# A change to a kernel

A Trainium2 kernel in raw Bass. Each change is traced through the code before it is run; then its result is given, and at the end why.

## The inputs

From the reference program:

~~~python
kernel_name = 'mk_adaln_attn_ffn_d2_seqx_r4_5018b5'
~~~

The reference program's inputs, by name, type and shape:

~~~text
x: float32 [8, 256, 256]
cond_1024: float32 [8, 256]
L0_cond_Wx: float32 [256, 1024]
L0_cond_Wh: float32 [256, 1024]
L0_cond_b: float32 [1024]
L0_attn_Wq: float32 [256, 256]
L0_attn_Wk: float32 [256, 256]
L0_attn_Wv: float32 [256, 256]
L0_attn_Wo: float32 [256, 256]
L0_cond2_Wx: float32 [256, 256]
L0_cond2_Wh: float32 [256, 256]
L0_cond2_b: float32 [256]
L0_ffn_Wm: float32 [256, 256]
L0_ffn_bm: float32 [256]
L0_ffn_expert_emb: float32 [32, 16]
L0_ffn_W1: float32 [16, 32, 128]
L0_ffn_b1: float32 [16, 128]
L0_ffn_W2: float32 [16, 128, 32]
L0_ffn_b2: float32 [16, 32]
L0_ffn_Wo: float32 [256, 256]
L0_ffn_bo: float32 [256]
L1_cond_Wx: float32 [256, 1024]
L1_cond_Wh: float32 [256, 1024]
L1_cond_b: float32 [1024]
L1_attn_Wq: float32 [256, 256]
L1_attn_bq: float32 [256]
L1_attn_Wk: float32 [256, 256]
L1_attn_bk: float32 [256]
L1_attn_Wv: float32 [256, 2048]
L1_attn_bv: float32 [2048]
L1_attn_gamma: float32 [256]
L1_attn_beta: float32 [256]
L1_cond2_W_z: float32 [256, 256]
L1_cond2_U_z: float32 [256, 256]
L1_cond2_C_z: float32 [256, 256]
L1_cond2_b_z: float32 [256]
L1_cond2_W_r: float32 [256, 256]
L1_cond2_U_r: float32 [256, 256]
L1_cond2_C_r: float32 [256, 256]
L1_cond2_b_r: float32 [256]
L1_cond2_W: float32 [256, 256]
L1_cond2_U: float32 [256, 256]
L1_cond2_C: float32 [256, 256]
L1_cond2_b: float32 [256]
L1_ffn_Wg: float32 [8, 256]
L1_ffn_routing_bias: float32 [8]
L1_ffn_W1: float32 [8, 682, 256]
L1_ffn_W2: float32 [8, 682, 256]
L1_ffn_W3: float32 [8, 256, 682]
L1_ffn_Ws1: float32 [682, 256]
L1_ffn_Ws2: float32 [682, 256]
L1_ffn_Ws3: float32 [256, 682]
~~~

## The kernel

This version passes the check below. Parts that the changes do not touch are left out, as marked.

~~~python
from contextlib import ExitStack
import numpy as np
import concourse.bass as bass
from concourse import mybir
F32 = mybir.dt.float32
F16 = mybir.dt.float16
U32 = mybir.dt.uint32
ALU = mybir.AluOpType
ACT = mybir.ActivationFunctionType
AX_X = mybir.AxisListType.X
P = 128
B = 8
T = 256
D = 256
KT = D // P
C = 16
CW = C * B
HALF = CW // 2
NCH = T // C
LAG = 4
NI = NCH + LAG
S = 64.0
G4 = 4 * D
HD = 32
# ... lines 25 to 30 stand in the diff
def z_use(slot, second):
    return slot + sum(1 for m in MISC if m < slot) + (1 if second and slot in MISC else 0)
Z_USES = z_use(C, False)
def at(i, per, k):
    return (i + 1) * per + k
def split_matmul(pe, out, w, x, start, last=False):
    ins = None
    for k in range(KT):
        for wp, xp in ((0, 0), (1, 0), (0, 1)):
            ins = pe.matmul(out, w[wp](k), x[xp](k), start=start, stop=last and k == KT - 1 and xp == 1,
# ... lines 41 to 47 stand in the diff
        def sem(name):
            return ctx.enter_context(nc.semaphore(name))
# ... lines 50 to 54 left out
        w1s = sb("w1s", [P, E1, P], F16)
        es = sb("es", [P, E1], F16)
# ... lines 57 to 67 left out
        iota = sb("iota", [P, E1])
# ... lines 69 to 87 left out
        x_h, x_l = tile("x_h"), tile("x_l")
# ... lines 89 to 91 left out
        x2, x2_h, x2_l = tile("x2", F32), tile("x2_h"), tile("x2_l")
# ... lines 93 to 97 left out
        den, num = tile("den", F32), tile("num", F32)
        dmx, rcd, att = tile("dmx", F32), tile("rcd", F32), tile("att", F32)
# ... lines 100 to 103 left out
        lg = sb("lg", [P, NH, E1])
        m8 = sb("m8", [P, NH, 8])
        i8 = sb("i8", [P, NH, 8], U32)
        idf = sb("idf", [P, NH, 2])
        rt = sb("rt", [P, 8, NH, E1])
        sm = sb("sm", [P, 2, NH])
        wts = sb("wts", [P, NH, E1])
# ... lines 111 to 129 left out
        with ExitStack() as st:
# ... lines 131 to 153 left out
            cleared = st.enter_context(nc.semaphore("cleared"))
# ... lines 155 to 191 left out
            def _(sp):
                for dst, src in loads[0::2]:
                    sp.dma_start(dst, src).then_inc(loaded, 16)
                for dst, src in consts:
                    sp.dma_start(dst, src).then_inc(loaded_const, 16)
                sp.wait_ge(row_done, 5)
                sp.dma_start(brow[1:2, :], s_bl[0:1, :]).then_inc(row_sent, 16)
                sp.wait_ge(row_sent, 16)
                sp.wait_ge(loaded_const, 16 * len(consts))
            @block.scalar
            def _(act):
                for dst, src in loads[1::2]:
                    act.dma_start(dst, src).then_inc(loaded, 16)
                act.wait_ge(loaded, 16 * len(loads))
                for src, hi, _lo, f in jobs():
                    act.activation(hi, src, ACT.Copy, scale=f).then_inc(hi_done, 1)
                for a, b, f in bias_jobs():
                    act.activation(brow[0:1, a:b], s_b[0:1, a:b], ACT.Copy, scale=f).then_inc(hi_done, 1)
# ... lines 210 to 241 left out
            def _(pool):
# ... lines 243 to 245 left out
                pool.memset(wts[:, :, :], 0.0).then_inc(cleared, 1)
# ... lines 247 to 251 left out
                pool.memset(xs[:, :, :], 0.0).then_inc(xs_cleared, 1)
# ... lines 253 to 256 left out
        a_pe, a_act, a_part, a_cell, a_tanh = (sem("a_" + n) for n in ("pe", "act", "part", "cell", "tanh"))
        e_pe, e_act, e_part, e_cell, e_tanh = (sem("e_" + n) for n in ("pe", "act", "part", "cell", "tanh"))
        a_hi, a_h32, a_lo = (sem("a_" + n) for n in ("hi", "h32", "lo"))
        e_hi, e_h32, e_lo = (sem("e_" + n) for n in ("hi", "h32", "lo"))
        c_pe, c_hi, c_32, c_lo = (sem("c_" + n) for n in ("pe", "hi", "32", "lo"))
        x_split, ac_copied, cc_copied, c_reset, e_reset = (
            sem(n) for n in ("x_split", "ac_copied", "cc_copied", "c_reset", "e_reset"))
        z_full, z_free, xy_full = sem("z_full"), sem("z_free"), sem("xy_full")
        g_hi, g_32, g_lo = sem("g_hi"), sem("g_32"), sem("g_lo")
        acc_done = sem("acc_done")
        prod_done, s_read, b_fin, x1_done, x1_split, x1_kept = (
            sem(n) for n in ("prod_done", "s_read", "b_fin", "x1_done", "x1_split", "x1_kept"))
# ... lines 269 to 283 stand in the diff
                out = bank[half][:, :, m, :]
                pe.matmul(out, bias(name + "_b", m), ones2[0:2, 0:HALF], start=first, stop=False,
                          skip_group_check=True)
                first = False
                last = split_matmul(pe, out, wh(name + "_wx", m), cols(xh, xl, half * HALF, (half + 1) * HALF), False)
            return last
        def project_c(pe):
            for m in range(KT):
                pe.matmul(g_c[:, :, m, :], bias("c_b", m), ones2[0:2, 0:CW], start=(m == 0), stop=False,
                          skip_group_check=True)
# ... lines 294 to 299 stand in the diff
            @block.vector
            def _(dve):
                first = xs[:, :, LAG * CW:(LAG + 1) * CW]
                dve.tensor_copy(x_h[:, :, :], first).then_inc(x_first, 1)
                dve.wait_ge(x_first, 1)
                dve.tensor_tensor(x_l[:, :, :], first, x_h[:, :, :], ALU.subtract).then_inc(x_first, 1)
            @block.tensor
            def _(pe):
                pe.wait_ge(x_first, 2)
                project_half(pe, "a", g_a, 0, x_h, x_l)
                project_half(pe, "e", g_e, 0, x2_h, x2_l)
                project_c(pe)
                for h in range(2):
                    pe.matmul(xy[h][:, :], w1s[:, 0, :], tst[:, 0:512], start=True, stop=True)
                pe.matmul(z[:, :], w1s[:, 0, :], tst[:, 0:512], start=True, stop=True).then_inc(primed, 1)
            @block.sync
# ... lines 316 to 321 stand in the diff
            with sp.Fori(0, NI) as i:
                sp.wait_ge(z_free, at(i, Z_USES, z_use(9, False) + 1))
                for r, part in enumerate((tk_h, tk_h, tk_l, tk_l)):
# ... lines 325 to 330 stand in the diff
                prev = (slot - 1) % C * B
                out = bank[slot // 8]
# ... lines 333 to 344 left out
                last.then_inc(done, 1)
# ... lines 346 to 476 left out
        def _(act):
# ... lines 478 to 503 left out
            with act.Fori(0, NI) as i:
                for slot in range(C):
# ... lines 506 to 521 left out
                    if slot == 12:
                        act.wait_ge(route, at(i, ROUTE, NH + 1))
                        act.activation(rt[:, 1, :, :], rt[:, 0, :, :], ACT.Tanh, scale=0.5).then_inc(route_t, 1)
        @block.gpsimd
        def _(pool):
            with pool.Fori(0, NI) as i:
                for slot in range(C):
                    b = slot % 2
                    if 1 <= slot <= 4:
                        p = slot - 1
                        m, s0 = p // 2, (p % 2) * HALF
                        if p == 0:
                            pool.wait_ge(z_free, at(i, Z_USES, 1))
                        q3 = qk[:, 0, m, s0:s0 + HALF].rearrange("p (t l) -> p t l", l=B)
                        k3 = qk[:, 1, m, s0:s0 + HALF].rearrange("p (t l) -> p t l", l=B)
                        pool.tensor_tensor(prod[:, p, :].rearrange("p (t l m) -> p t l m", l=B, m=B),
                                           q3.unsqueeze(3).to_broadcast([P, 8, B, B]),
                                           k3.unsqueeze(2).to_broadcast([P, 8, B, B]),
                                           ALU.mult).then_inc(prod_done, 1)
                    for h in range(2):
# ... lines 542 to 544 left out
                        pool.tensor_tensor(hm_l[:, b, r], hm32[:, b, r], hm_h[:, b, r],
                                           ALU.subtract).then_inc(g_lo, 1)
# ... lines 547 to 555 stand in the diff
                dve.wait_ge(act_sem, at(i, C, slot + 1))
                dve.scalar_tensor_tensor(out=pt[:, 0, :], in0=g[:, 16:32], scalar=1.0, in1=c[:, :], op0=ALU.add,
                                         op1=ALU.mult).then_inc(part, 1)
                dve.scalar_tensor_tensor(out=pt[:, 1, :], in0=g[:, 0:16], scalar=1.0, in1=g[:, 48:64], op0=ALU.add,
                                         op1=ALU.mult).then_inc(part, 1)
                dve.wait_ge(part, at(i, 32, 2 * slot + 2))
                dve.scalar_tensor_tensor(out=c[:, :], in0=pt[:, 0, :], scalar=0.5, in1=pt[:, 1, :], op0=ALU.mult,
                                         op1=ALU.add).then_inc(cell_sem, 1)
            def state(i, slot, g, tc, f, hh, hl, tanh_sem, hi_sem, h32_sem, lo_sem):
# ... lines 565 to 574 left out
                dve.tensor_tensor(hl[:, :, r], f3, hh[:, :, r], ALU.subtract).then_inc(lo_sem, 1)
            def combine(i, slot):
# ... lines 577 to 581 left out
                dve.wait_ge(acc_done, at(i, E1, slot))
                if e == 0:
                    dve.wait_ge(route, at(i, ROUTE, ROUTE))
                dve.tensor_tensor(tmp[:, slot % 2, :, :], zz, w, ALU.mult).then_inc(z_free, 1)
                dve.wait_ge(z_free, at(i, Z_USES, z_use(slot, False)))
                if e == 0:
                    dve.tensor_copy(a3, tmp[:, slot % 2, :, :]).then_inc(acc_done, 1)
                else:
                    dve.tensor_tensor(a3, a3, tmp[:, slot % 2, :, :], ALU.add).then_inc(acc_done, 1)
            def scores(i, slot):
                def z_wait():
                    dve.wait_ge(z_full, at(i, Z_USES, z_use(slot, False) + 1))
                z_read = at(i, Z_USES, z_use(slot, False) + 1)
                if 2 <= slot <= 5:
                    p = slot - 2
                    m, s0 = p // 2, (p % 2) * HALF
                    b = p % 2
                    z_wait()
                    dve.tensor_tensor(sw[:, b, :].rearrange("p (t c) -> p t c", c=B * B),
                                      z[:, :].rearrange("p (t c) -> p t c", c=B * B),
                                      wcos[:, :].unsqueeze(1).to_broadcast([P, 8, B * B]), ALU.mult).then_inc(z_free, 1)
# ... lines 603 to 609 stand in the diff
                    b = p % 2
                    v3 = vv[:, m, s0:s0 + HALF].rearrange("p (t l) -> p t l", l=B)
# ... lines 612 to 624 stand in the diff
                z_read = at(i, Z_USES, z_use(slot, False) + 1)
                if slot == 6:
                    dve.wait_ge(s_read, at(i, 20, 20))
                    dve.tensor_tensor(att[:, :, :], num[:, :, :], rcd[:, :, :], ALU.mult).then_inc(b_fin, 1)
# ... lines 629 to 631 left out
                    dve.tensor_tensor(at_l[:, :, :], att[:, :, :], at_h[:, :, :], ALU.subtract).then_inc(b_fin, 1)
                elif slot == 7:
                    z_wait()
                    dve.wait_ge(x1_kept, at(i, 1, 0))
                    dve.scalar_tensor_tensor(out=x1[:, :, :], in0=z[:, 0:KT * CW].rearrange("p (k n) -> p k n", n=CW),
                                             scalar=1.0 / S, in1=xs[:, :, bass.ds((i + (LAG - 1)) * CW, CW)],
                                             op0=ALU.mult, op1=ALU.add).then_inc(x1_done, 1)
                    dve.wait_ge(x1_done, at(i, 1, 1))
# ... lines 640 to 650 stand in the diff
                    dve.tensor_scalar(tk_h[:, :, :], z3, 1.0 / S, None, ALU.mult).then_inc(tk_split, 1)
                    dve.wait_ge(tk_split, at(i, 1, 1))
                    dve.scalar_tensor_tensor(out=tk_l[:, :, :], in0=z3, scalar=1.0 / S, in1=tk_h[:, :, :], op0=ALU.mult,
                                             op1=ALU.subtract).then_inc(z_free, 1)
                elif slot == 11:
                    dve.wait_ge(tokens_in, at(i, TIN, TIN))
                    dve.wait_ge(xy_full, at(i, 32, 2 * slot))
                    z_wait()
                    dve.tensor_scalar(lg[:, :, :].rearrange("p h e -> p (h e)"), z[:, 0:NH * E1], 1.0 / S, None,
# ... lines 660 to 679 stand in the diff
                    dve.tensor_scalar(om_h[:, :, :], z3, 1.0 / S, None, ALU.mult).then_inc(om_split, 1)
# ... lines 681 to 712 stand in the diff
                    dve.wait_ge(x2_done, at(i, 1, 1))
                    dve.tensor_copy(x2_h[:, :, :], x2[:, :, :]).then_inc(z_free, 1)
                    dve.wait_ge(z_free, z_read)
                    dve.tensor_tensor(x2_l[:, :, :], x2[:, :, :], x2_h[:, :, :], ALU.subtract).then_inc(x2_split, 1)
            with dve.Fori(0, NI) as i:
# ... lines 718 to 727 stand in the diff
                        dve.tensor_copy(ac_h[:, :, :], a_hh[:, :, :]).then_inc(ac_copied, 1)
                        dve.tensor_copy(ac_l[:, :, :], a_hl[:, :, :]).then_inc(ac_copied, 1)
# ... lines 730 to 742 stand in the diff
                        dve.tensor_copy(cc_l[:, :, :], c_hl[:, :, :]).then_inc(cc_copied, 1)
                        dve.wait_ge(cc_copied, at(i, 2, 2))
                        for j, hist in enumerate((c_hh, c_hl)):
                            dve.tensor_scalar(rst[:, j, :].rearrange("p (k b) -> p k b", b=B), hist[:, :, CW - B:CW],
                                              keep[:, 0, bass.ds(i, 1)], None, ALU.mult).then_inc(c_reset, 1)
                        dve.wait_ge(c_reset, at(i, 4, 2))
                        for j, hist in enumerate((c_hh, c_hl)):
                            dve.scalar_tensor_tensor(out=hist[:, :, CW - B:CW], in0=h0c[:, j], scalar=keep[:, 1, bass.ds(i, 1)],
                                                     in1=rst[:, j, :].rearrange("p (k b) -> p k b", b=B), op0=ALU.mult,
                                                     op1=ALU.add).then_inc(c_reset, 1)
                    if slot == 15:
                        dve.wait_ge(e_lo, at(i, C, C))
                        dve.tensor_tensor(hs1[:, :, bass.ds(i * CW, CW)], e_hh[:, :, :], e_hl[:, :, :],
                                          ALU.add).then_inc(e_reset, 1)
# ... lines 757 to 761 left out
                        for j, hist in enumerate((e_hh, e_hl)):
                            dve.scalar_tensor_tensor(out=hist[:, :, CW - B:CW], in0=h0e[:, j],
                                                     scalar=keep[:, 3, bass.ds(i, 1)],
                                                     in1=rst[:, 2 + j, :].rearrange("p (k b) -> p k b", b=B),
                                                     op0=ALU.mult, op1=ALU.add).then_inc(e_reset, 1)
# ... lines 767 to 773 left out
def layernorm(nc, hs1, mean_w, gamma, beta, mean, var):
    W = 512
    with ExitStack() as ctx:
        def sb(name, shape, dt=F32):
            return ctx.enter_context(nc.sbuf_tensor(name, shape, dt))
        def sem(name):
            return ctx.enter_context(nc.semaphore(name))
# ... lines 781 to 789 left out
            def _(sp):
                for s, n in per:
                    sp.sem_inc(s, n)
        with nc.Block() as block:
            @block.tensor
            def _(pe):
                with pe.Fori(0, T * B // W) as j:
                    x = hs1[:, :, bass.ds(j * W + LAG * CW, W)]
                    pe.wait_ge(kept, at(j, 4, 0))
                    for k in range(KT):
                        last = pe.matmul(mean[:, :], mean_w[:, :], x[:, k, :], start=(k == 0), stop=(k == KT - 1))
                    last.then_inc(mean_pe, 1)
                    pe.wait_ge(sq_ready, at(j, 1, 1))
                    for k in range(KT):
                        last = pe.matmul(var[:, :], mean_w[:, :], sq[:, k, :], start=(k == 0), stop=(k == KT - 1))
                    last.then_inc(var_pe, 1)
            @block.scalar
            def _(act):
                act.activation(first_root[:, :], mean_w[:, 0:1], ACT.Sqrt)
                with act.Fori(0, T * B // W) as j:
                    act.wait_ge(d_ready, at(j, 1, 1))
                    act.activation(sq[:, :, :], dd[:, :, :], ACT.Square).then_inc(sq_ready, 1)
                    act.wait_ge(steps, at(j, NST, 1))
                    act.activation(root[:, :], va[:, :], ACT.Sqrt).then_inc(root_ready, 1)
            @block.vector
            def _(dve):
                with dve.Fori(0, T * B // W) as j:
                    x = hs1[:, :, bass.ds(j * W + LAG * CW, W)]
                    dve.wait_ge(mean_pe, at(j, 1, 1))
                    dve.tensor_tensor(dd[:, :, :], x, mean[:, :].unsqueeze(1).to_broadcast([P, KT, W]),
                                      ALU.subtract).then_inc(d_ready, 1)
                    dve.wait_ge(var_pe, at(j, 1, 1))
                    dve.tensor_scalar(va[:, :], var[:, :], 4 * LN_EPS, None, ALU.add).then_inc(steps, 1)
                    dve.wait_ge(root_ready, at(j, 1, 1))
                    dve.reciprocal(y[:, :], root[:, :]).then_inc(steps, 1)
# ... lines 825 to 830 left out
                    dve.scalar_tensor_tensor(out=rstd[:, :], in0=vy[:, :], scalar=1.5, in1=y[:, :], op0=ALU.add,
# ... lines 832 to 835 left out
                                                 in1=rstd[:, :], op0=ALU.mult, op1=ALU.mult).then_inc(kept, 1)
# ... lines 837 to 843 stand in the diff
        def sem(name):
            return ctx.enter_context(nc.semaphore(name))
# ... lines 846 to 865 left out
        with ExitStack() as st:
# ... lines 867 to 888 left out
            def _(sp):
                for dst, src in loads:
                    sp.dma_start(dst, src).then_inc(loaded, 16)
                sp.wait_ge(lo_done, len(jobs))
                sp.dma_start(brow[1:2, :], s_bl[0:1, :]).then_inc(row_sent, 16)
                sp.wait_ge(row_sent, 16)
            @block.scalar
            def _(act):
                act.wait_ge(loaded, 16 * len(loads))
                act.wait_ge(v_sum, KT + 1)
                for src, hi, _lo in jobs:
                    act.activation(hi, src, ACT.Copy, scale=S).then_inc(hi_done, 1)
            @block.vector
            def _(dve):
# ... lines 903 to 913 left out
                dve.tensor_reduce(s_b[0:1, 2 * D:3 * D], s_b8[0:1, :, :], AX_X, ALU.add).then_inc(v_sum, 1)
                for n, (src, hi, lo) in enumerate(jobs):
                    dve.wait_ge(hi_done, n + 1)
                    dve.scalar_tensor_tensor(out=lo, in0=src, scalar=S, in1=hi, op0=ALU.mult,
                                             op1=ALU.subtract).then_inc(lo_done, 1)
        layernorm(nc, hs1, mean_w, gamma, beta, *(b[:, :, :].rearrange("p s n -> p (s n)") for b in (pq, pk)))
        xn_steps, proj_pe = sem("xn_steps"), sem("proj_pe")
        proj_read, qk_split, v_split = sem("proj_read2"), sem("qk_split"), sem("v_split")
        sc_pe, neg_max, exp_done, t_pe, pt_hi, pt_lo, pv_pe = (
            sem(n) for n in ("sc_pe", "neg_max", "exp_done", "t_pe", "pt_hi", "pt_lo", "pv_pe"))
        r_done, att_done, att_sent = sem("r_done"), sem("att_done"), sem("att_sent")
# ... lines 925 to 928 left out
        with nc.Block() as block:
            @block.sync
            def _(sp):
                for s, n in per:
                    sp.sem_inc(s, n)
            @block.tensor
            def _(pe):
                for bank in (pt[0][:, :, :].rearrange("p s n -> p (s n)"), pt[1][:, :, :].rearrange("p s n -> p (s n)"),
                             po[:, :, :, :].rearrange("p h s j -> p (h s j)")):
# ... lines 938 to 944 stand in the diff
            with sp.Fori(0, B) as b:
                sp.wait_ge(att_done, at(b, 1, 2))
                for s_ in range(TT):
                    sp.dma_start(rows[bass.ds(b, 1), :, :, s_, :].rearrange("o p h j -> (o p) h j"),
                                 att[:, :, s_, :]).then_inc(att_sent, 16)
            sp.wait_ge(att_sent, 16 * TT * (B + 2))
# ... lines 951 to 1061 left out
        def _(dve):
# ... lines 1063 to 1086 left out
            with dve.Fori(0, B) as b:
                for h in range(NH):
                    if h == 0:
                        for j, (lo, hi, bank, f) in enumerate(((q_l, q_h, pq, float(DK) ** -0.5 / S),
                                                               (k_l, k_h, pk, 1.0 / S))):
                            dve.wait_ge(proj_read, at(b, 3, j + 1))
                            dve.scalar_tensor_tensor(out=lo[:, :, :], in0=bank[:, :, :], scalar=f, in1=hi[:, :, :],
                                                     op0=ALU.mult, op1=ALU.subtract).then_inc(qk_split, 1)
# ... lines 1095 to 1100 left out
                    if h == 2:
                        finish(b)
                        dve.wait_ge(proj_read, at(b, 3, 3))
                        dve.scalar_tensor_tensor(out=v_l[:, :, :], in0=pv[:, :, :], scalar=1.0 / S, in1=v_h[:, :, :],
                                                 op0=ALU.mult, op1=ALU.subtract).then_inc(v_split, 1)
                    if h == 2:
                        split_x(b + 1, rows(1)[:, :, :, bass.ds(b, 1)].rearrange("p k t o -> p k (t o)"))
            inverse(B)
# ... lines 1109 to 1119 stand in the diff
GM = HM // 2
NI3 = NCH + 1
# ... lines 1122 to 1134 stand in the diff
        wg = [sb(f"wg{p}", [P, KT, E2], F16) for p in range(2)]
        vt_h, vt_l = sb("vt_h", [P, 6, B], F16), sb("vt_l", [P, 6, B], F16)
        rrow = sb("rrow", [2, E2], F16)
# ... lines 1138 to 1140 left out
        iota = sb("iota3", [P, E2, TOP2])
        k2 = "(k p) n -> p k n"
        with ExitStack() as st:
# ... lines 1144 to 1146 left out
            s_row = st.enter_context(nc.sbuf_tensor("s_row", [1, G3 + E2], F32))
            s_rl = st.enter_context(nc.sbuf_tensor("s_rl", [1, E2], F16))
            s_wg = st.enter_context(nc.sbuf_tensor("s_wg", [P, KT, E2], F32))
            s_cond = st.enter_context(nc.sbuf_tensor("s_cond3", [P, KT, B], F32))
            s_one = st.enter_context(nc.sbuf_tensor("s_one", [1, B], F32))
            vps = st.enter_context(nc.psum_tensor("vps", [P, 6, B], F32))
            loaded, ready, vt_pe, vt_read, cast, low, low_m, row_sent = (
                st.enter_context(nc.semaphore("g_" + n)) for n in
                ("loaded", "ready", "vt_pe", "vt_read", "cast", "low", "low_m", "row_sent"))
# ... lines 1156 to 1167 stand in the diff
                    src = t["m_w3"][m * P:(m + 1) * P, e:e + n, :]
                    work.append((src, (n, D), m3_h[:, e:e + n, m, :], m3_l[:, e:e + n, m, :], S))
            def staged_at(n):
                _src, (a, b), _hi, _lo, _f = work[n]
# ... lines 1172 to 1188 left out
            def _(sp):
                for dst, src in loads:
                    sp.dma_start(dst, src).then_inc(loaded, 16)
                sp.wait_ge(vt_pe, 1)
                for n, (src, *_rest) in enumerate(work):
                    if n >= 2:
                        sp.wait_ge(cast, len(smalls) + n - 1)
                        sp.wait_ge(low_m, n - 1)
                    sp.dma_start(staged_at(n), src).then_inc(staged[n % 2], 16)
                sp.wait_ge(low, 5)
                sp.dma_start(rrow[1:2, :], s_rl[0:1, :]).then_inc(row_sent, 16)
                sp.wait_ge(row_sent, 16)
            @block.gpsimd
            def _(pool):
                pool.memset(s_one[0:1, :], 1.0).then_inc(ready, 1)
                pool.memset(ones2[:, :], 1.0).then_inc(ready, 1)
            @block.tensor
            def _(pe):
                pe.wait_ge(loaded, 16 * len(loads))
                pe.wait_ge(ready, 2)
                for m in range(6):
                    pe.matmul(vps[:, m, :], s_row[0:1, m * P:(m + 1) * P], s_one[0:1, :], start=(m == 0), stop=False,
                              skip_group_check=True)
                    for k in range(KT):
                        last = pe.matmul(vps[:, m, :], s_c[:, k, m * P:(m + 1) * P], s_cond[:, k, :], start=False,
                                         stop=(k == KT - 1), skip_group_check=True)
                last.then_inc(vt_pe, 1)
            @block.scalar
            def _(act):
                act.wait_ge(loaded, 16 * len(loads))
                for src, hi, _lo, f in smalls:
                    act.activation(hi, src, ACT.Copy, scale=f).then_inc(cast, 1)
                for n, (_src, _shape, hi, _lo, f) in enumerate(work):
                    act.wait_ge(staged[n % 2], 16 * (n // 2 + 1))
                    act.activation(hi, staged_at(n), ACT.Copy, scale=f).then_inc(cast, 1)
# ... lines 1224 to 1245 left out
        x2r = tile("x2r", F32)
# ... lines 1247 to 1258 left out
        lg = sb("lg3", [P, E2])
        m8 = sb("m83", [P, 8])
        i8 = sb("i83", [P, 8], U32)
        idf = sb("idf3", [P, TOP2])
        eq = sb("eq", [P, E2, TOP2])
        rt = sb("rt3", [P, 4, E2])
        sm = sb("sm3", [P, 3])
        wts = sb("wts3", [P, EA])
# ... lines 1267 to 1277 left out
        hc_copied, route, x3_done, x3_split, out_done = (
            sem(n) for n in ("hc_copied", "route3", "x3_done", "x3_split", "out_done"))
        exp_done = sem("exp3")
        rows_in, out_sent = sem("rows_in"), sem("out_sent")
# ... lines 1282 to 1288 left out
        def project_half(pe, half):
            first = True
            for m in range(6):
                o = g_b[half][:, :, m, :]
                for v in (vt_h, vt_l):
                    pe.matmul(o, ident_h[:, :], v[:, m, :].unsqueeze(1).to_broadcast([P, 8, B]), start=first,
# ... lines 1295 to 1297 left out
                r = slice(half * HALF, (half + 1) * HALF)
                last = split_matmul(pe, o, w, (lambda k: gx_h[:, k, r], lambda k: gx_l[:, k, r]), False)
            return last
        def load_rows(sp, c, done):
            for b in range(B):
# ... lines 1303 to 1309 stand in the diff
                                 start=(k == 0), stop=True, skip_group_check=True)
            return last
        def add_rows(dve, dst):
            return dve.tensor_tensor(dst.rearrange("p k (t b) -> p k t b", b=B),
                                     z[:, 0:D].rearrange("p (k b t) -> p k t b", k=KT, b=B),
                                     x2r[:, :, :].rearrange("p k (t b) -> p k t b", b=B), ALU.add)
        with ExitStack() as st:
            cleared, hid_zero, pad_sent, x_in, x_tr, x_out, x_first = (
                st.enter_context(nc.semaphore("f_" + n)) for n in
# ... lines 1319 to 1321 left out
            def _(pool):
                for tl in (g_hh, g_hl, hc_l):
                    pool.memset(tl[:, :, :], 0.0)
                pool.memset(hc_h[:, :, :], 0.0).then_inc(hid_zero, 1)
                pool.memset(x3[:, :, 0:OLAG * CW], 0.0)
                for tl in (a_h, a_l, th):
                    pool.memset(tl[:, :, :], 0.0)
                pool.memset(h32[:, :], 0.0)
                pool.memset(acc[:, :], 0.0).then_inc(cleared, 1)
                pool.memset(wts[:, 0:E2], 0.0)
                pool.memset(wts[:, E2:EA], 1.0 / S)
            @block.sync
            def _(sp):
                load_rows(sp, 0, x_in)
                sp.wait_ge(cleared, 1)
                sp.dma_start(attd[B * T * D:(B * T + 2 * C) * D].rearrange("(r d) -> r d", d=D),
                             acc[0:2 * C, :]).then_inc(pad_sent, 16)
                sp.wait_ge(pad_sent, 16)
                for s, n in per:
                    sp.sem_inc(s, n)
# ... lines 1342 to 1356 left out
            def _(dve):
                dve.wait_ge(x_in, 16 * (B + 1))
                dve.wait_ge(x_tr, 1)
                c0 = x3[:, :, OLAG * CW:(OLAG + 1) * CW]
                add_rows(dve, c0).then_inc(x_out, 1)
                dve.wait_ge(x_out, 1)
                dve.tensor_copy(gx_h[:, :, :], c0).then_inc(x_first, 1)
                dve.wait_ge(x_first, 1)
                dve.tensor_tensor(gx_l[:, :, :], c0, gx_h[:, :, :], ALU.subtract).then_inc(x_first, 1)
        block = ctx.enter_context(nc.Block())
        @block.sync
        def _(sp):
            with sp.Fori(0, NI3) as i:
                sp.wait_ge(x3_done, at(i, 1, 0))
                load_rows(sp, i + 1, rows_in)
                sp.wait_ge(out_done, at(i, 1, 1))
                sp.dma_start(out[:, :, bass.ds(i * CW, CW)], outc[:, :, :]).then_inc(out_sent, 16)
            sp.wait_ge(out_done, at(NI3, 1, 1))
            sp.dma_start(out[:, :, NI3 * CW:(NI3 + 1) * CW], outc[:, :, :]).then_inc(out_sent, 16)
            sp.wait_ge(out_sent, 16 + 16 * (NI3 + 1))
# ... lines 1377 to 1504 left out
        def _(pool):
            def low(i, slot):
                for g, n in before(slot):
                    pool.wait_ge(a_hi, at(i, GRP, n + 1))
                    pool.tensor_tensor(a_l[:, g % 2, :], a32[:, g % 2, :], a_h[:, g % 2, :],
                                       ALU.subtract).then_inc(a_lo, 1)
            with pool.Fori(0, NI3) as i:
                for slot in range(C):
                    low(i, slot)
            low(NI3, 0)
        @block.vector
        def _(dve):
# ... lines 1517 to 1582 left out
            with dve.Fori(0, NI3) as i:
                for slot in range(C):
# ... lines 1585 to 1610 left out
                    dve.scalar_tensor_tensor(out=g_hh[:, :, rr], in0=zc[:, :].rearrange(kb, b=B), scalar=-0.5,
                                             in1=zm[:, :].rearrange(kb, b=B), op0=ALU.mult, op1=ALU.add).then_inc(h_hi, 1)
                    dve.scalar_tensor_tensor(out=h32[:, :], in0=zc[:, :], scalar=-0.5, in1=zm[:, :], op0=ALU.mult,
                                             op1=ALU.add).then_inc(h_new, 1)
                    dve.wait_ge(h_hi, at(i, C, slot + 1))
                    dve.wait_ge(h_new, at(i, C, slot + 1))
                    dve.tensor_tensor(g_hl[:, :, rr], h32[:, :].rearrange(kb, b=B), g_hh[:, :, rr],
                                      ALU.subtract).then_inc(h_lo, 1)
# ... lines 1619 to 1624 left out
            add_expert(NI3, 0)
# ... lines 1626 to 1643 stand in the diff
    th = np.pi / 2 * np.arange(1, B + 1) / B
    tr = lambda a: np.ascontiguousarray(np.transpose(a))
    hidden = lambda r, s: np.ascontiguousarray(np.concatenate([d[r], d[s][None]]).transpose(2, 0, 1))
    down = np.concatenate([d["L1_ffn_W3"], d["L1_ffn_Ws3"][None]]).transpose(2, 0, 1)
    cut = (HM - 1) * P
# ... lines 1649 to 1687 left out
~~~

## The check

Each version is built for the chip and then run in the instruction-level simulator with its race detector on. The run must end, and the outputs must be finite and agree with the reference within bounds. A version can fail by a data race, a semaphore race, a deadlock, NaN or inf, wrong values, a read of memory that it has not written, or a refusal by the build. The simulator fills memory that was never written with NaN and refuses most reads of bytes that still belong to an earlier tile.

## Change 1, to the kernel above

~~~diff
--- before.py
+++ after.py
@@ -25,6 +25,11 @@
 NH = D // HD
 E1 = 16
 EPS_Z = 1e-6
+E2 = 8
+EA = E2 + 1
+TOP2 = 4
+HF = D * 2 * 4 // 3
+HM = 6
 C0 = 9
 W1_0 = 11
 MISC = (0, 1, 2, 3, 4, 5, 7, 9, 11, 12, 13, 14)
@@ -41,7 +46,7 @@
                             skip_group_check=True)
             start = False
     return ins
-def pipeline_one(nc, t, xs, hs1):
+def pipeline_one(nc, t, xs, hs1, x2d):
     with ExitStack() as ctx:
         def sb(name, shape, dt=F32):
             return ctx.enter_context(nc.sbuf_tensor(name, shape, dt))
@@ -269,15 +274,16 @@
         tk_split, tokens_in, t_copied, route, route_t, wt_split = (
             sem(n) for n in ("tk_split", "tokens_in", "t_copied", "route", "route_t", "wt_split"))
         TIN = 16 * 16
-        om_split, x2_done, x2_split, x2_kept = (sem(n) for n in ("om_split", "x2_done", "x2_split", "x2_kept"))
+        om_split, x2_done, x2_split, x2_sent = (sem(n) for n in ("om_split", "x2_done", "x2_split", "x2_sent"))
         ROUTE = 2 * NH + 12
+        CHOSEN = 2 * NH + 2
         per = [(a_pe, 16), (a_act, 16), (a_part, 32), (a_cell, 16), (a_tanh, 16), (a_hi, 16), (a_h32, 16), (a_lo, 16),
                (e_pe, 16), (e_act, 16), (e_part, 32), (e_cell, 16), (e_tanh, 16), (e_hi, 16), (e_h32, 16), (e_lo, 16),
                (c_pe, 16), (c_hi, 16), (c_32, 16), (c_lo, 16), (x_split, 2), (ac_copied, 2), (cc_copied, 2),
                (c_reset, 4), (e_reset, 6), (z_full, Z_USES), (z_free, Z_USES - 1), (xy_full, 31), (g_hi, 32),
                (g_32, 32), (g_lo, 32), (acc_done, 16), (prod_done, 4), (s_read, 20),
                (b_fin, 3), (x1_done, 1), (x1_split, 1), (x1_kept, 1), (tk_split, 1), (tokens_in, TIN), (t_copied, 1), (wt_split, 1),
-               (route, ROUTE), (route_t, 1), (om_split, 1), (x2_done, 1), (x2_split, 1), (x2_kept, 1)]
+               (route, ROUTE), (route_t, 1), (om_split, 1), (x2_done, 1), (x2_split, 1), (x2_sent, 16)]
         def project_half(pe, name, bank, half, xh, xl):
             first = True
             for m in range(8):
@@ -294,6 +300,7 @@
                 last = split_matmul(pe, g_c[:, :, m, :], wh("c_wx", m), cols(x1_h, x1_l, 0, CW), False)
             return last
         with ExitStack() as st:
+            pad_sent = st.enter_context(nc.semaphore("pad_sent1"))
             x_first = st.enter_context(nc.semaphore("x_first"))
             primed = st.enter_context(nc.semaphore("primed"))
             block = st.enter_context(nc.Block())
@@ -316,6 +323,8 @@
             def _(sp):
                 for s, n in per:
                     sp.sem_inc(s, n)
+                sp.dma_start(x2d[:, :, NI * CW:(NI + 1) * CW], xs[:, :, 0:CW]).then_inc(pad_sent, 16)
+                sp.wait_ge(pad_sent, 16)
         block = ctx.enter_context(nc.Block())
         @block.sync
         def _(sp):
@@ -325,6 +334,9 @@
                     for q in range(P // HD):
                         dst = tnew[r * HD:(r + 1) * HD, :].rearrange("p (k q n) -> p k q n", k=KT, n=CW)[:, :, q, :]
                         sp.dma_start(dst, part[q * HD:(q + 1) * HD, :, :]).then_inc(tokens_in, 16)
+                sp.wait_ge(x2_done, at(i, 1, 1))
+                sp.dma_start(x2d[:, :, bass.ds(i * CW, CW)], x2[:, :, :]).then_inc(x2_sent, 16)
+            sp.wait_ge(x2_sent, 16 * (NI + 1))
         @block.tensor
         def _(pe):
             def lstm_step(i, slot, name, bank, hh, hl, hi_sem, lo_sem, done):
@@ -547,9 +559,6 @@
                     if slot == 7:
                         pool.wait_ge(x1_done, at(i, 1, 1))
                         pool.tensor_copy(xs[:, :, bass.ds((i + (LAG - 1)) * CW, CW)], x1[:, :, :]).then_inc(x1_kept, 1)
-                    if slot == 14:
-                        pool.wait_ge(x2_done, at(i, 1, 1))
-                        pool.tensor_copy(xs[:, :, bass.ds((i + (LAG - 3)) * CW, CW)], x2[:, :, :]).then_inc(x2_kept, 1)
         @block.vector
         def _(dve):
             def cell(i, slot, g, pt, c, act_sem, part, cell_sem):
@@ -603,7 +612,21 @@
                     dve.wait_ge(z_free, z_read)
                     dve.tensor_reduce(den[:, m, s0:s0 + HALF], sw[:, b, :].rearrange("p (c m) -> p c m", m=B), AX_X,
                                       ALU.add).then_inc(s_read, 1)
-            def weigh_values(i, slot):
+            def between_a(i, slot):
+                if 3 <= slot <= 6:
+                    p = slot - 3
+                    m, s0 = p // 2, (p % 2) * HALF
+                    dve.wait_ge(s_read, at(i, 20, 5 * p + 3))
+                    dve.tensor_scalar(dmx[:, m, s0:s0 + HALF], den[:, m, s0:s0 + HALF], EPS_Z, None,
+                                      ALU.max).then_inc(s_read, 1)
+                    dve.wait_ge(s_read, at(i, 20, 5 * p + 4))
+                    dve.reciprocal(rcd[:, m, s0:s0 + HALF], dmx[:, m, s0:s0 + HALF]).then_inc(s_read, 1)
+                elif slot == 13:
+                    dve.wait_ge(route_t, at(i, 1, 1))
+                    dve.tensor_scalar(rt[:, 4, :, :], rt[:, 1, :, :], -1.0, 1.0, ALU.mult, ALU.add).then_inc(route, 1)
+                    dve.wait_ge(route, at(i, ROUTE, CHOSEN + 4))
+                    dve.reciprocal(rt[:, 5, :, :], rt[:, 4, :, :]).then_inc(route, 1)
+            def between_e(i, slot):
                 if 2 <= slot <= 5:
                     p = slot - 2
                     m, s0 = p // 2, (p % 2) * HALF
@@ -612,13 +635,51 @@
                     dve.tensor_tensor(sv[:, b, :].rearrange("p (t l m) -> p t l m", l=B, m=B),
                                       sw[:, b, :].rearrange("p (t l m) -> p t l m", l=B, m=B),
                                       v3.unsqueeze(2).to_broadcast([P, 8, B, B]), ALU.mult).then_inc(s_read, 1)
+                elif slot == 12:
+                    dve.wait_ge(route, at(i, ROUTE, NH))
+                    dve.tensor_tensor(rt[:, 0, :, :], lg[:, :, :], m8[:, :, 0].unsqueeze(2).to_broadcast([P, NH, E1]),
+                                      ALU.subtract).then_inc(route, 1)
+                elif slot == 13:
+                    dve.wait_ge(route, at(i, ROUTE, CHOSEN + 5))
+                    dve.scalar_tensor_tensor(out=rt[:, 6, :, :], in0=rt[:, 1, :, :], scalar=1.0, in1=rt[:, 5, :, :],
+                                             op0=ALU.add, op1=ALU.mult).then_inc(route, 1)
+            def late(i, slot):
+                if 2 <= slot <= 5:
+                    p = slot - 2
+                    m, s0 = p // 2, (p % 2) * HALF
+                    b = p % 2
                     dve.wait_ge(s_read, at(i, 20, 5 * p + 2))
                     dve.tensor_reduce(num[:, m, s0:s0 + HALF], sv[:, b, :].rearrange("p (c m) -> p c m", m=B), AX_X,
                                       ALU.add).then_inc(s_read, 1)
-                    dve.tensor_scalar(dmx[:, m, s0:s0 + HALF], den[:, m, s0:s0 + HALF], EPS_Z, None,
-                                      ALU.max).then_inc(s_read, 1)
-                    dve.wait_ge(s_read, at(i, 20, 5 * p + 4))
-                    dve.reciprocal(rcd[:, m, s0:s0 + HALF], dmx[:, m, s0:s0 + HALF]).then_inc(s_read, 1)
+                elif slot == 8:
+                    nxt = xs[:, :, bass.ds((i + (LAG + 1)) * CW, CW)]
+                    dve.tensor_scalar(x_h[:, :, :], nxt, 1.0, None, ALU.mult).then_inc(x_split, 1)
+                    dve.wait_ge(x_split, at(i, 2, 1))
+                    dve.tensor_tensor(x_l[:, :, :], nxt, x_h[:, :, :], ALU.subtract).then_inc(x_split, 1)
+                elif slot == 11:
+                    for h in range(NH):
+                        dve.max(m8[:, h, :], lg[:, h, :]).then_inc(route, 1)
+                elif slot == 12:
+                    for h in range(NH):
+                        dve.max_index(i8[:, h, :], m8[:, h, :], lg[:, h, :]).then_inc(route, 1)
+                    dve.wait_ge(route, at(i, ROUTE, 2 * NH + 1))
+                    dve.tensor_copy(idf[:, :, :], i8[:, :, 0:2]).then_inc(route, 1)
+                    dve.wait_ge(route, at(i, ROUTE, CHOSEN))
+                    io = iota[:, :].unsqueeze(1).to_broadcast([P, NH, E1])
+                    for j in range(2):
+                        dve.tensor_tensor(rt[:, 2 + j, :, :], io, idf[:, :, j].unsqueeze(2).to_broadcast([P, NH, E1]),
+                                          ALU.is_equal).then_inc(route, 1)
+                    dve.wait_ge(route, at(i, ROUTE, CHOSEN + 2))
+                    dve.tensor_tensor(rt[:, 2, :, :], rt[:, 2, :, :], rt[:, 3, :, :], ALU.add).then_inc(route, 1)
+                elif slot == 13:
+                    dve.wait_ge(route, at(i, ROUTE, CHOSEN + 6))
+                    dve.tensor_reduce(sm[:, 0, :], rt[:, 6, :, :], AX_X, ALU.add).then_inc(route, 1)
+                    dve.tensor_tensor(rt[:, 7, :, :], rt[:, 6, :, :], rt[:, 2, :, :], ALU.mult).then_inc(route, 1)
+                    dve.wait_ge(route, at(i, ROUTE, CHOSEN + 8))
+                    dve.reciprocal(sm[:, 1, :], sm[:, 0, :]).then_inc(route, 1)
+                    dve.wait_ge(route, at(i, ROUTE, CHOSEN + 9))
+                    dve.tensor_tensor(wts[:, :, :], rt[:, 7, :, :], sm[:, 1, :].unsqueeze(2).to_broadcast([P, NH, E1]),
+                                      ALU.mult).then_inc(route, 1)
             def misc(i, slot):
                 def z_wait():
                     dve.wait_ge(z_full, at(i, Z_USES, z_use(slot, False) + 1))
@@ -640,11 +701,6 @@
                     dve.tensor_copy(x1_h[:, :, :], x1[:, :, :]).then_inc(z_free, 1)
                     dve.wait_ge(z_free, z_read)
                     dve.tensor_tensor(x1_l[:, :, :], x1[:, :, :], x1_h[:, :, :], ALU.subtract).then_inc(x1_split, 1)
-                elif slot == 8:
-                    nxt = xs[:, :, bass.ds((i + (LAG + 1)) * CW, CW)]
-                    dve.tensor_scalar(x_h[:, :, :], nxt, 1.0, None, ALU.mult).then_inc(x_split, 1)
-                    dve.wait_ge(x_split, at(i, 2, 1))
-                    dve.tensor_tensor(x_l[:, :, :], nxt, x_h[:, :, :], ALU.subtract).then_inc(x_split, 1)
                 elif slot == 9:
                     z_wait()
                     z3 = z[:, 0:KT * CW].rearrange("p (k n) -> p k n", n=CW)
@@ -660,20 +716,11 @@
                                       ALU.mult).then_inc(z_free, 1)
                     dve.wait_ge(z_free, z_read)
                     dve.tensor_copy(tst[:, :], tnew[:, :]).then_inc(t_copied, 1)
-                    for h in range(NH):
-                        dve.max(m8[:, h, :], lg[:, h, :]).then_inc(route, 1)
                 elif slot == 12:
                     z_wait()
                     dve.tensor_copy(wt_h[:, :], z[:, 0:P]).then_inc(wt_split, 1)
                     dve.wait_ge(wt_split, at(i, 1, 1))
                     dve.tensor_tensor(wt_l[:, :], z[:, 0:P], wt_h[:, :], ALU.subtract).then_inc(z_free, 1)
-                    dve.wait_ge(route, at(i, ROUTE, NH))
-                    dve.tensor_tensor(rt[:, 0, :, :], lg[:, :, :], m8[:, :, 0].unsqueeze(2).to_broadcast([P, NH, E1]),
-                                      ALU.subtract).then_inc(route, 1)
-                    for h in range(NH):
-                        dve.max_index(i8[:, h, :], m8[:, h, :], lg[:, h, :]).then_inc(route, 1)
-                    dve.wait_ge(route, at(i, ROUTE, 2 * NH + 1))
-                    dve.tensor_copy(idf[:, :, :], i8[:, :, 0:2]).then_inc(route, 1)
                 elif slot == 13:
                     z_wait()
                     z3 = z[:, 0:KT * CW].rearrange("p (k n) -> p k n", n=CW)
@@ -681,32 +728,9 @@
                     dve.wait_ge(om_split, at(i, 1, 1))
                     dve.scalar_tensor_tensor(out=om_l[:, :, :], in0=z3, scalar=1.0 / S, in1=om_h[:, :, :], op0=ALU.mult,
                                              op1=ALU.subtract).then_inc(z_free, 1)
-                    dve.wait_ge(z_free, z_read)
-                    n = 2 * NH + 2
-                    io = iota[:, :].unsqueeze(1).to_broadcast([P, NH, E1])
-                    dve.wait_ge(route, at(i, ROUTE, n))
-                    for j in range(2):
-                        dve.tensor_tensor(rt[:, 2 + j, :, :], io, idf[:, :, j].unsqueeze(2).to_broadcast([P, NH, E1]),
-                                          ALU.is_equal).then_inc(route, 1)
-                    dve.wait_ge(route_t, at(i, 1, 1))
-                    dve.tensor_scalar(rt[:, 4, :, :], rt[:, 1, :, :], -1.0, 1.0, ALU.mult, ALU.add).then_inc(route, 1)
-                    dve.wait_ge(route, at(i, ROUTE, n + 3))
-                    dve.reciprocal(rt[:, 5, :, :], rt[:, 4, :, :]).then_inc(route, 1)
-                    dve.tensor_tensor(rt[:, 2, :, :], rt[:, 2, :, :], rt[:, 3, :, :], ALU.add).then_inc(route, 1)
-                    dve.wait_ge(route, at(i, ROUTE, n + 5))
-                    dve.scalar_tensor_tensor(out=rt[:, 6, :, :], in0=rt[:, 1, :, :], scalar=1.0, in1=rt[:, 5, :, :],
-                                             op0=ALU.add, op1=ALU.mult).then_inc(route, 1)
-                    dve.wait_ge(route, at(i, ROUTE, n + 6))
-                    dve.tensor_reduce(sm[:, 0, :], rt[:, 6, :, :], AX_X, ALU.add).then_inc(route, 1)
-                    dve.tensor_tensor(rt[:, 7, :, :], rt[:, 6, :, :], rt[:, 2, :, :], ALU.mult).then_inc(route, 1)
-                    dve.wait_ge(route, at(i, ROUTE, n + 8))
-                    dve.reciprocal(sm[:, 1, :], sm[:, 0, :]).then_inc(route, 1)
-                    dve.wait_ge(route, at(i, ROUTE, n + 9))
-                    dve.tensor_tensor(wts[:, :, :], rt[:, 7, :, :], sm[:, 1, :].unsqueeze(2).to_broadcast([P, NH, E1]),
-                                      ALU.mult).then_inc(route, 1)
                 elif slot == 14:
                     z_wait()
-                    dve.wait_ge(x2_kept, at(i, 1, 0))
+                    dve.wait_ge(x2_sent, at(i, 16, 0))
                     dve.scalar_tensor_tensor(out=x2[:, :, :], in0=z[:, 0:KT * CW].rearrange("p (k n) -> p k n", n=CW),
                                              scalar=1.0 / S, in1=xs[:, :, bass.ds((i + (LAG - 3)) * CW, CW)],
                                              op0=ALU.mult, op1=ALU.add).then_inc(x2_done, 1)
@@ -718,10 +742,11 @@
                 for slot in range(C):
                     combine(i, slot)
                     cell(i, slot, ga, pa, ca, a_act, a_part, a_cell)
+                    between_a(i, slot)
                     state(i, slot, ga, ta, fa, a_hh, a_hl, a_tanh, a_hi, a_h32, a_lo)
                     if 2 <= slot <= 5:
                         scores(i, slot)
-                    elif slot in MISC[2:] or slot in (6, 8, 12):
+                    elif slot in MISC[2:] or slot == 6:
                         misc(i, slot)
                     if slot == 15:
                         dve.wait_ge(a_lo, at(i, C, C))
@@ -730,13 +755,14 @@
                     if slot == 0:
                         dve.wait_ge(e_reset, at(i, 6, 0))
                     cell(i, slot, ge, pe_, ce, e_act, e_part, e_cell)
+                    between_e(i, slot)
                     s = (slot - C0) % C
                     dve.wait_ge(c_hi, at(i, C, slot + 1))
                     dve.wait_ge(c_32, at(i, C, slot + 1))
                     dve.tensor_tensor(c_hl[:, :, s * B:(s + 1) * B], c32[:, :].rearrange("p (k b) -> p k b", b=B),
                                       c_hh[:, :, s * B:(s + 1) * B], ALU.subtract).then_inc(c_lo, 1)
                     state(i, slot, ge, te_, fe, e_hh, e_hl, e_tanh, e_hi, e_h32, e_lo)
-                    weigh_values(i, slot)
+                    late(i, slot)
                     if slot == C0 - 1:
                         dve.wait_ge(c_lo, at(i, C, C0))
                         dve.tensor_copy(cc_h[:, :, :], c_hh[:, :, :]).then_inc(cc_copied, 1)
@@ -837,7 +863,7 @@
                     dve.wait_ge(kept, at(j, 4, 2))
                     for k in range(KT):
                         dve.tensor_scalar(x[:, k, :], xg[:, k, :], beta[:, k:k + 1], None, ALU.add).then_inc(kept, 1)
-def attention_two(nc, t, hs1, attd):
+def attention_two(nc, t, hs1, attd, m12_h, m12_l):
     with ExitStack() as ctx:
         def sb(name, shape, dt=F32):
             return ctx.enter_context(nc.sbuf_tensor(name, shape, dt))
@@ -938,7 +964,29 @@
                     for j in range(4):
                         pe.matmul(bank[:, j * P:(j + 1) * P], pt_h[:, 0, 0, 0:P], v_h[:, 0, 0:P], start=(j == 0),
                                   stop=True, skip_group_check=True)
+        m_stage = [sb(f"m_stage{j}", [P, 3, HF]) for j in range(2)]
+        m_staged = [sem(f"m_staged{j}") for j in range(2)]
+        m_split = sem("m_split")
         block = ctx.enter_context(nc.Block())
+        @block.gpsimd
+        def _(pool):
+            work = [(m, k, e) for m in range(2) for k in range(KT) for e in range(0, EA, 3)]
+            def load(n):
+                m, k, e = work[n]
+                pool.dma_start(m_stage[n % 2][:, :, :], t[("m_w1", "m_w2")[m]][k * P:(k + 1) * P, e:e + 3, :])\
+                    .then_inc(m_staged[n % 2], 16)
+            load(0)
+            load(1)
+            for n, (m, k, e) in enumerate(work):
+                hi, lo = m12_h[:, m, k, e:e + 3, :], m12_l[:, m, k, e:e + 3, :]
+                pool.wait_ge(m_staged[n % 2], 16 * (n // 2 + 1))
+                pool.tensor_scalar(hi, m_stage[n % 2][:, :, :], S / 2, None, ALU.mult).then_inc(m_split, 1)
+                pool.wait_ge(m_split, 2 * n + 1)
+                pool.scalar_tensor_tensor(out=lo, in0=m_stage[n % 2][:, :, :], scalar=S / 2, in1=hi, op0=ALU.mult,
+                                          op1=ALU.subtract).then_inc(m_split, 1)
+                if n + 2 < len(work):
+                    pool.wait_ge(m_split, 2 * n + 2)
+                    load(n + 2)
         @block.sync
         def _(sp):
             rows = attd[0:B * T * D].rearrange("(b h s p j) -> b p h s j", h=NH, s=TT, p=P, j=HV)
@@ -1109,11 +1157,6 @@
             low(B, -2)
             low(B, -1)
             finish(B)
-E2 = 8
-EA = E2 + 1
-TOP2 = 4
-HF = D * 2 * 4 // 3
-HM = 6
 M_OFF = [min(m * P, HF - P) for m in range(HM)]
 G3 = 3 * D
 GRP = 2 * EA
@@ -1122,13 +1165,12 @@
 OLAG = 2
 SLOT_GROUPS = [[0], [1], [2], [3], [4], [5], [6], [7, 8], [9], [10], [11], [12], [13], [14], [15], [16, 17]]
 MISC3 = (0, 3, 6)
-def pipeline_two(nc, t, arena, attd, x2d, out):
+def pipeline_two(nc, t, arena, attd, x2d, m12_h, m12_l, out):
     with ExitStack() as ctx:
         def sb(name, shape, dt=F32):
             return ctx.enter_context(nc.sbuf_tensor(name, shape, dt))
         def sem(name):
             return ctx.enter_context(nc.semaphore(name))
-        m12_h, m12_l = sb("m12_h", [P, 2, KT, EA, HF], F16), sb("m12_l", [P, 2, KT, EA, HF], F16)
         m3_h, m3_l = sb("m3_h", [P, EA, HM, D], F16), sb("m3_l", [P, EA, HM, D], F16)
         gx_w = [sb(f"gx_w{p}", [P, KT, G3], F16) for p in range(2)]
         gu_w = [sb(f"gu_w{p}", [P, KT, G3], F16) for p in range(2)]
@@ -1156,12 +1198,6 @@
             staged = [st.enter_context(nc.semaphore(f"staged{j}")) for j in range(2)]
             stage = [arena[:, j, 0:E2 * D] for j in range(2)]
             work = []
-            for m in range(2):
-                for k in range(KT):
-                    for e in range(0, EA, 3):
-                        src = t[("m_w1", "m_w2")[m]][k * P:(k + 1) * P, e:e + 3, :]
-                        work.append((src, (3, HF), m12_h[:, m, k, e:e + 3, 0:HF], m12_l[:, m, k, e:e + 3, 0:HF],
-                                     S / 2))
             for m in range(HM):
                 for e in range(0, EA, 8):
                     n = min(8, EA - e)
@@ -1303,7 +1339,7 @@
                 sp.dma_start(attr[b * C:(b + 1) * C, :],
                              attd[bass.ds(c * (C * D) + b * T * D, C * D)].rearrange("(t d) -> t d", d=D))\
                     .then_inc(done, 16)
-            sp.dma_start(x2r[:, :, :], x2d[:, :, bass.ds(c * CW, CW)]).then_inc(done, 16)
+            sp.dma_start(x2r[:, :, :], x2d[:, :, bass.ds((c + (LAG - 1)) * CW, CW)]).then_inc(done, 16)
         def turn_rows(pe):
             for k in range(KT):
                 last = pe.matmul(z[:, k * P:(k + 1) * P], attr[:, k * P:(k + 1) * P], ident[:, :], is_transpose=True,
@@ -1626,18 +1662,15 @@
             add_expert(NI3, 2)
             misc(NI3, 3)
 def build_kernel(nc, t, out):
-    x2d = nc.dram_tensor("x2_dram", (P, KT, (NCH + 2) * CW), F32).ap()
+    x2d = nc.dram_tensor("x2_dram", (P, KT, (NI + 1) * CW), F32).ap()
     attd = nc.dram_tensor("attention_dram", ((B * T + 2 * C) * D,), F32).ap()
     with nc.sbuf_tensor("hs1", [P, KT, NI * CW + B], F32) as hs1:
         with nc.sbuf_tensor("xs", [P, KT, (NCH + 2 * LAG + 1) * CW], F32) as xs:
-            pipeline_one(nc, t, xs, hs1)
-            with nc.semaphore("x2_sent") as x2_sent, nc.Block() as block:
-                @block.sync
-                def _(sp):
-                    sp.dma_start(x2d, xs[:, :, LAG * CW:(LAG + NCH + 2) * CW]).then_inc(x2_sent, 16)
-                    sp.wait_ge(x2_sent, 16)
-        attention_two(nc, t, hs1, attd)
-        pipeline_two(nc, t, hs1, attd, x2d, out)
+            pipeline_one(nc, t, xs, hs1, x2d)
+        with (nc.sbuf_tensor("m12_h", [P, 2, KT, EA, HF], F16) as m12_h,
+              nc.sbuf_tensor("m12_l", [P, 2, KT, EA, HF], F16) as m12_l):
+            attention_two(nc, t, hs1, attd, m12_h, m12_l)
+            pipeline_two(nc, t, hs1, attd, x2d, m12_h, m12_l, out)
 def _layout(d):
     f = np.float32
     head = np.arange(P) // 16
~~~

### Trace

1. Hunks in order.
- Constants `E2` to `HM` move to the top.
- `pipeline_one` takes `x2d`. `x2_kept` becomes `x2_sent` (16 in `per`), and `CHOSEN` is added.
- A pad DMA from `xs[:, :, 0:CW]` to the last chunk of `x2d` is added with `pad_sent`.
- The sync loop stores `x2` each trip, with a final wait.
- Pool loses its copy of `x2` into `xs`.
- `weigh_values` is split into `between_a`, `between_e` and `late`. The routing and the `x_h`/`x_l` split move there. `misc` loses those parts and one `z_free` wait.
- `attention_two` gains `m_stage`, `m_staged`, `m_split` and a Pool stream that fills `m12_h`/`m12_l`.
- `pipeline_two` receives `m12_*`, drops 12 work items, and reads `x2d` at `c + (LAG - 1)`.
- `build_kernel` enlarges `x2d` and opens `m12_*` earlier.

2. Constants. `HF = 256*8//3 = 682`, using `D`, which is defined above. `EA = 9`. `M_OFF` still follows `HF` and `HM`. No name is used early.

3. `x2_sent` counts. It starts at 16 through `sp.sem_inc`. DVE waits `at(i, 16, 0)`: 16 at i=0, 32 at i=1 (trip 0's store landed), 320 at i=19. Final wait: `16 * (NI + 1)` = 336 = 16 + 20*16. The store waits `x2_done` at i+2, with 1 preset. DVE cannot produce the next `x2` before the previous store completes, so one DMA at a time uses this semaphore. The Trainium skill's DMA page warns about two in flight sharing one; that does not arise.

4. Can the sync queue deadlock? Its trip is: `z_free` at slot 9, sixteen token DMAs, `x2_done` of slot 14. DVE needs `tokens_in` at slot 11, issued before the `x2_done` wait. Next trip's tokens follow this trip's slot 14. No cycle.

5. Is x1 or x2 in `xs` still needed by someone? Slot 14 reads chunk i+1. Pool writes x1 at chunk i+3, so i+1 came from trip i-2. DVE's slot 7 wait `x1_kept` at i+1 covers trips through i-1. Slot 8 reads chunk i+5, which Pool has not reached. The former x2 copy fed only the final dump among printed lines. Chunk 0 is never a target (x1 starts at chunk 3), and `pool.memset(xs[:, :, :], 0.0)` in the earlier setup wrote it; the pad reads zeros.

6. Index shift. The old dump began at chunk `LAG`, and x2 of trip i went to chunk i+1, so c = i-3. The new store is at i = c+3 = `c + (LAG - 1)`. `load_rows` runs c = 0 to 17, since i+1 reaches `NI3` = 17. c=0 reads chunk 3, c=16 reads 19 (trip 19), and c=17 reads 20, the pad. `x2d` holds 21 chunks. Every chunk read is written, and pad and loop ranges are disjoint.

7. `s_read`, 20 per trip.
- Slot 2 (p=0): den 1, sv 2, wait 2, num 3.
- Slot 3 `between_a`: wait 3, dmx 4, wait 4, rcd 5. `scores(3)` comes after it and makes den 6.
- Slot 5: num 18. Slot 6 `between_a`: 19, 20.
- `misc(6)` then waits 20, and runs after `between_a` in the loop.

The wait at `5p+3` covers den, also for the same-engine read, which the skill's Vector page says the drain does not protect. `sv` and `sw` alternate by p%2, and their old readers are passed by those waits.

8. `route`, `ROUTE` = 28, `CHOSEN` = 18.
- Slot 11 `late`: eight max, 8.
- Slot 12 `between_e`: wait 8, rt0 gives 9.
- Slot 12 `late`: max_index to 17, wait 17, idf 18, wait 18, compares 20, wait 20, rt2 sum 21.
- Slot 13 `between_a`: rt4 22 = CHOSEN+4, wait, rt5 23.
- Slot 13 `between_e`: wait 23, rt6 24.
- Slot 13 `late`: wait 24, reduce 25, product 26, wait 26, reciprocal 27, wait 27, wts 28.

Each wait names the producer it needs. `lg` was passed by `dve.wait_ge(z_free, z_read)` in `misc(11)`.

9. ACT and the routing. ACT waits `NH + 1` = 9 in its `if slot == 12`. DVE makes 9 after `cell` for e in slot 12, which needs `e_act`. ACT's slot body precedes that `if`; lines 506 to 521 are left out, but an `e_act` of slot 12 placed in them precedes the wait. DVE asks for `route_t` at slot 13, after `a_act` of 13, which follows slot 12. `rt[:, 1]` is rewritten only after route 9 of the new trip, above the old reader's 24.

10. Does `combine` see wts in time? `e == 0` waits route 28 on DVE itself. Slot 13's chain now ends after `combine(13)`, as it did when it sat in `misc(13)`. Any e==0 slot after 13 still finds it done, and slot 14's combine comes after `late(13)`.

11. The removed `z_free` wait in slot 13. It preceded no operation on `om_l` by DVE. The next slot's `combine` waits `z_use(14, False)` on `z_free`, which covers the same increment.

12. `x_split` is now produced after `cell` e and `state` e of slot 8. If PE waits for it before its e step of slot 8, DVE would stop. PE's placement is in omitted lines 346 to 476, so this stays open. The write being later cannot worsen a WAR with PE's half-1 reads.

13. Pool stream. `work` has 2*2*3 = 12 items. n=0: wait `m_staged0` 16, hi, wait `m_split` 1, lo, wait 2, load(2). n=5: `m_staged1` 48, waits 11 and 12, load(7). n=11: 96, hi, wait 23, lo gives 24, no load. The increment for load n+2 is issued only after both reads of that stage and after its previous wait. Each stage has its own semaphore. Shapes are [P,3,682] on both sides; scale `S / 2` equals the removed item's. All operands are SBUF, which Pool can reach. Is `scalar_tensor_tensor` legal on Pool? The skill states no restriction, and printed code runs only `tensor_tensor`, memset and copy there, so a build risk remains. Whether the omitted attention block already has a Pool body is not visible.

14. Readers of `m12_*` are in `pipeline_two`, after the attention block closes. The last lo increment is not awaited on Pool, but the two functions are in different blocks. Split coverage e = 0..8 in threes, k and m in full: no unwritten bytes.

15. Space. `m12_*`: 2*49104 = 98208 bytes; `pipeline_two` held these already, so its sum is unchanged. In attention: plus hs1 20544 and stages 16368 gives 135120, leaving roughly 77 KB against about 208 KiB for the attention tiles. The full total cannot be formed. Their setup staging is closed before `m_stage` opens.

16. `pipeline_two` work: 6*2 = 12 items. Waits `len(smalls) + n - 1` and `n - 1` derive from list positions, so they adapt.

17. Weighing. No certain fault is found. Remaining risks: PE's unseen `x_split` wait (hang), the Pool instruction or attention space (build). The riskiest new access is the `x2` store against its rewrite, closed by `dve.wait_ge(x2_sent, at(i, 16, 0))`. A pass is expected.

Verdict before the run: it passes the check (chance of passing: 80 in 100).

### Result

The version was refused by the build.

~~~text
ValueError: I-5171: Engine Pool is invalid for TensorScalarPtr instruction. Must be DVE. A scalar_tensor_tensor runs only on the Vector engine (DVE), and the compiler refuses the program. Use nc.vector.scalar_tensor_tensor
  line 1717, in kernel: build_kernel(nc, t, out)
  line 1672, in build_kernel: attention_two(nc, t, hs1, attd, m12_h, m12_l)
  line 971, in attention_two: @block.gpsimd
  line 985, in _: pool.scalar_tensor_tensor(out=lo, in0=m_stage[n % 2][:, :, :], scalar=S / 2, in1=hi, op0=ALU.mult,
~~~

## Trying a fix

Step 13 named this fault as a build risk. The refused call, line 985 of the message, is `pool.scalar_tensor_tensor(out=lo, ...)`, which only DVE may run. Every other printed `scalar_tensor_tensor` is on `dve`. Pool needs the scaling and the subtraction as two instructions.

~~~diff
--- before.py
+++ after.py
@@ -982,9 +982,11 @@
                 pool.wait_ge(m_staged[n % 2], 16 * (n // 2 + 1))
                 pool.tensor_scalar(hi, m_stage[n % 2][:, :, :], S / 2, None, ALU.mult).then_inc(m_split, 1)
-                pool.wait_ge(m_split, 2 * n + 1)
-                pool.scalar_tensor_tensor(out=lo, in0=m_stage[n % 2][:, :, :], scalar=S / 2, in1=hi, op0=ALU.mult,
-                                          op1=ALU.subtract).then_inc(m_split, 1)
+                pool.wait_ge(m_split, 3 * n + 1)
+                pool.tensor_scalar(m_stage[n % 2][:, :, :], m_stage[n % 2][:, :, :], S / 2, None,
+                                   ALU.mult).then_inc(m_split, 1)
+                pool.wait_ge(m_split, 3 * n + 2)
+                pool.tensor_tensor(lo, m_stage[n % 2][:, :, :], hi, ALU.subtract).then_inc(m_split, 1)
                 if n + 2 < len(work):
-                    pool.wait_ge(m_split, 2 * n + 2)
+                    pool.wait_ge(m_split, 3 * n + 3)
                     load(n + 2)
         @block.sync
~~~

Pool keeps the `tensor_scalar` form that the build passed before line 985, and the kernel already subtracts on Pool with `tensor_tensor`. Scaling by 32 is exact, so `hi` and `lo` keep their values. `m_split` counts three per item, ending at 36, and each wait covers the producer and the in-place rewrite. No space is added. The refusal may have hidden faults in `pipeline_two`'s allocation or in the unseen `x_split` wait. Chance of passing: 77 in 100.

The patched version passed the check.

The patched version passed, in a simulator run and not on a chip. The pass confirms that the build accepts the three Pool instructions and that the values agree with the reference. The patch cures the fault and keeps the split on Pool during attention. It gives up the unscaled data in `m_stage` and adds one instruction and one wait per item. The feared faults in allocation and at `x_split` did not appear.

## Why change 1 failed

The deciding rule comes from the build's message: a `scalar_tensor_tensor` runs only on the Vector engine. The operands do not matter to it, so SBUF operands that Pool can reach do not make the call legal. The build stops there, before any semaphore count or value is tested. Before the change no printed Pool body held this operation; these twelve items were in the work list of `pipeline_two`, where `act.activation(hi, staged_at(n), ACT.Copy, scale=f)` makes the high half.

On a chip. The build refuses this version, so no program exists and nothing reaches a chip.

The trace in hindsight. Step 13 reached the very call and asked "Is `scalar_tensor_tensor` legal on Pool?", then wrote "The skill states no restriction" and closed with "a build risk remains", so the question was left open. Step 17 kept it only as a remaining risk beside a forecast of 80.

The printed code gave a hint, as step 13 itself noted: the printed arithmetic on Pool before the change is `tensor_tensor`, beside `memset` and `tensor_copy`. That is a hint and not proof, since the stream's `tensor_scalar` had no printed Pool use before it either and builds. It still put this call among the least supported in the change, so the pass that step 17 expected was the false conclusion.

The recounted sums hold: `m_split` waits 11 and 12 at n=5, 98208 bytes for the two `m12` tensors, `ROUTE` 28, and 336 for the final `x2_sent` wait. The trace named no certain second fault. The lines behind the `x_split` doubt of step 12 stand unchanged in the patched version, so no hang came of it there.

To carry over. When a change moves arithmetic to the Pool engine, check each instruction name for that engine separately: `scalar_tensor_tensor` is refused there, while `tensor_scalar` and `tensor_tensor` on these SBUF operands build.
